# A change to a kernel

A Trainium2 kernel in raw Bass. Each change is traced through the code before it is run; then its result is given, and at the end why.

## The inputs

The reference program's inputs, by name, type and shape:

~~~text
L0_attn_x: float32 [2, 1024, 128]
L0_attn_W_in: float32 [128, 128]
L0_attn_W_k: float32 [256, 128]
L0_attn_W_v: float32 [256, 128]
L0_attn_W_q: float32 [256, 128]
L0_attn_W_beta: float32 [256, 128]
L0_attn_b_beta: float32 [8, 32]
L0_attn_W_out: float32 [128, 256]
L0_ffn_Wqkv: float32 [6, 128, 3072]
L0_ffn_q_scale: float32 [6, 64]
L0_ffn_k_scale: float32 [6, 64]
L0_ffn_Wo: float32 [6, 1024, 128]
L0_ffn_ln_g: float32 [6, 128]
L0_ffn_ln_b: float32 [6, 128]
L0_ffn_W1: float32 [6, 128, 682]
L0_ffn_b1: float32 [6, 682]
L0_ffn_W2: float32 [6, 341, 128]
L0_ffn_b2: float32 [6, 128]
~~~

## The kernel

This version passes the check below. Parts that the changes do not touch are left out, as marked.

~~~python
from contextlib import ExitStack
from functools import partial
import numpy as np
import concourse.bass as bass
from concourse import mybir
F32 = mybir.dt.float32
I32 = mybir.dt.int32
U32 = mybir.dt.uint32
ALU = mybir.AluOpType
ACT = mybir.ActivationFunctionType
AX_X = mybir.AxisListType.X
P = 128
DIM = 128
LAYERS = 6
HEADS, DH = 16, 64
WIN = 32
INNER = HEADS * DH
PAIRS = HEADS // 2
FF = int(DIM * 4 * 2 / 3)
RH, RN = 8, 32
RG = RH * RN // P
UNROLL, BLOCK = 8, 4
FF_CUTS = [(0, 128), (128, 256), (256, FF)]
LN_EPS = 1e-5
BANK = 512
RSQRT_MAGIC = float(0x5F3759DF)
ORDER = [("turnq", 0), ("turnk", 0), ("scorea", 0), ("scoreb", 0), ("turnq", 1), ("turnk", 1), ("mask", 0),
         ("prob", 0), ("scorea", 1), ("scoreb", 1), ("load", 0), ("q", 0), ("k", 0),
         ("mask", 1), ("pturna", 0), ("pturnb", 0), ("prob", 1), ("pva", 0), ("pvb", 0), ("v", 0), ("wo", 0),
         ("sumsq", 0), ("norm", 0), ("load", 1), ("q", 1), ("k", 1),
         ("ln", 0), ("cent", 0), ("cosine", 0), ("rope", 0), ("var", 0), ("pturna", 1), ("pturnb", 1), ("pva", 1),
         ("pvb", 1), ("v", 1), ("wo", 1),
         ("up", 0), ("ln", 1), ("cent", 1), ("sumsq", 1), ("norm", 1), ("var", 1), ("gate", 0), ("gturn", 0), ("up", 1),
         ("down", 0), ("gate", 1), ("gturn", 1), ("cosine", 1), ("rope", 1), ("down", 1)]
AHEAD = ("load", "q", "k", "sumsq", "norm", "cosine", "rope", "v")
RING_USES = {"turnq": 2, "turnk": 2, "q": 2, "k": 2, "pturna": 2, "pturnb": 2, "v": 2}
def ring_offsets(order):
    at, out = 0, {}
    for name, b in order:
        if name in RING_USES:
            out[name, b] = at
            at += RING_USES[name]
    return out, at
FIRST = [s for s in ORDER if s[0] in AHEAD]
RING_AT, RING_N = ring_offsets(ORDER)
RING_AT0, RING_N0 = ring_offsets(FIRST)
ARENA = 23360
def build(nc, x, tables, mask, ident_in, spread_in, W_in, W_k, W_v, W_q, W_beta, b_beta, W_out,
          Wqkv, q_scale, k_scale, Wo, ln_g, ln_b, W1, b1, W2, b2, out, layers=LAYERS, phases=2):
    B, T, _ = x.shape
    POS = T // P
    SLOTS = POS * B
    ITERS = layers * POS
    A_N, B_N = 2 * (ITERS + 1), 2 * ITERS
    X_N = SLOTS + B_N
    X_BASE = [0, X_N + SLOTS]
    R_N = RING_N0 + RING_N * ITERS
    with ExitStack() as ctx:
        def sb(name, shape, dt=F32):
            return ctx.enter_context(nc.sbuf_tensor(name, shape, dt))
        def sem(name):
            return ctx.enter_context(nc.semaphore(name))
        arena = sb("arena", [P, ARENA])
        def carver(start=0):
            at = [start]
            def cut(shape):
                n = int(np.prod(shape[1:]))
                a, at[0] = at[0], at[0] + n
                assert at[0] <= ARENA, at[0]
                v = arena[0:shape[0], a:a + n]
                if len(shape) == 2:
                    return v
                names = "abcde"[:len(shape) - 1]
                return v.rearrange(f"p ({' '.join(names)}) -> p {' '.join(names)}",
                                   **dict(zip(names[1:], shape[2:])))
            cut.at = at
            return cut
        ffn, rec = carver(), carver()
        x_in = sb("x_in", [P, SLOTS, DIM])
        x_tok = sb("x_tok", [P, SLOTS, DIM])
        wqkv = sb("wqkv", [DIM, 2, 3 * INNER])
        wo = sb("wo", [P, 2, PAIRS, DIM])
        w1 = sb("w1", [DIM, 2, 2 * FF])
        w2 = sb("w2", [P, 2, 3, DIM])
# ... lines 85 to 125 left out
        GR = B * RG
# ... lines 127 to 151 left out
        gate = carver(rec.at[0])([P, T, GR])
        ring = [ctx.enter_context(nc.psum_tensor(f"ring{j}", [P, BANK], F32)) for j in range(2)]
        psS = ctx.enter_context(nc.psum_tensor("psS", [P, 2 * BANK], F32))
        psO = ctx.enter_context(nc.psum_tensor("psO", [P, 2 * BANK], F32))
        psM = [ctx.enter_context(nc.psum_tensor(f"psM{j}", [P, BANK], F32)) for j in range(2)]
# ... lines 157 to 168 left out
        chunk_out = sem("chunk_out")
        qn_ready = sem("qn_ready")
        rt_ready = sem("rt_ready")
        rs_ready = sem("rs_ready")
        rot_ready = sem("rot_ready")
# ... lines 174 to 207 left out
        q_spread = sem("q_spread")
# ... lines 209 to 221 left out
        W_DMAS = 14
        C_DMAS = 5
        CONSTS = 8
        LINKS = {"sumsq": 4, "norm": 1 + 12, "cosine": 1, "mask": 1, "prob": 2, "var": 1 + 12}
        links_at, links_n = {}, 0
        for step in ORDER:
            links_at[step] = links_n
            links_n += LINKS.get(step[0], 0)
        links_at0, links_n0 = {}, 0
        for step in FIRST:
            links_at0[step] = links_n0
            links_n0 += LINKS.get(step[0], 0)
        LN_LINKS = 3 + 12
        D_N = LN_LINKS + links_n0 + links_n * ITERS
        D_BASE = [0, D_N + LN_LINKS]
        def nA(ph, i1, b):
            return i1 * 2 + (A_N * ph + b)
        def nB(ph, i, b):
            return i * 2 + (B_N * ph + b)
        def ring_base(ph, i):
            return i * RING_N + (R_N * ph + RING_N0)
        def earlier(name, step):
            return sum(s[0] == name for s in ORDER[:ORDER.index(step)])
        def loads_of(ph, l):
            return l * (16 * W_DMAS) + 16 * W_DMAS * (layers * ph + 1)
        def slot_of(i, b):
            return (i % POS) * B + b
        def par(i):
            return (i // POS) % 2
        kq_dram = nc.dram_tensor("kq_dram", [2, 4, T, GR, RN], F32, kind="Internal").ap()
        R_ITERS = T // UNROLL
        HALVES = UNROLL // BLOCK
        BCOLS = BLOCK * GR * RN
        QCOLS = GR * RN
        N_PIECES = [3, SLOTS // 4, SLOTS // 4, RG * SLOTS // 4, RG * SLOTS // 4, SLOTS]
        PIECE = [sum(N_PIECES[:n]) for n in range(len(N_PIECES) + 1)]
        R_DMAS = 8
        STORES = SLOTS // 2 * 2 * RG
        def wait_apart(eng, *waits):
            values = [(sem_, v if isinstance(v, int) else eng.snap(v)) for sem_, v in waits]
            eng.wait_ge(consts, CONSTS)
            for sem_, v in values:
                eng.wait_ge(sem_, v)
        def ffn_over(eng):
            eng.wait_ge(fin, 1)
            eng.wait_ge(rot_ready, A_N)
            eng.wait_ge(v_rest, 16 * A_N)
            eng.wait_ge(chunk_out, R_N)
        START = 1
        early = {nc.tensor: (y_done, y2_done, ub_done), nc.scalar: (oT_ready, fs_ready, keys_ready),
                 nc.vector: (s_read, p_ready, gate_ready, arg_ready),
                 nc.gpsimd: (qp_ready,)}
        block = ctx.enter_context(nc.Block())
        @block.sync
        def _(sp):
            def load_layer(l, half):
                def put(dst, src):
                    sp.dma_start(dst, src).then_inc(in_w, 16)
                at, ly = bass.ds(half, 1), bass.ds(l, 1)
                put(wqkv[:, at, :], Wqkv[ly].rearrange("l d n -> d l n"))
                put(wo[:, at, :, :].rearrange("p s k n -> p (s k) n"), Wo[ly].rearrange("l (k p) n -> p (l k) n", p=P))
                put(w1[:, at, :], W1[ly].rearrange("l d n -> d l n"))
                for j, (a, z) in enumerate(FF_CUTS):
# ... lines 285 to 292 left out
            def v_shift(ph, i1, b, rb, first=False):
                n = nA(ph, i1, b)
                if first and ph == 0:
                    sp.wait_ge(consts, CONSTS)
                else:
                    sp.wait_ge(pv_done, nB(ph, i1 - 1, b) + 1)
                sp.dma_start(v_sh[0:WIN, b, :], v_al[P - WIN:P, b, :]).then_inc(v_edge, 16)
                sp.wait_ge(chunk_out, rb + 2)
                sp.dma_start(v_sh[WIN:P, b, :], v_al[0:P - WIN, b, :]).then_inc(v_rest, 16)
            for b in range(B):
                sp.dma_start(x_in[:, b::B, :], x[b].rearrange("(s t) d -> t s d", t=P)).then_inc(in_x, 16)
            sp.dma_start(ident[:, :], ident_in).then_inc(in_const, 16)
            sp.dma_start(rope_base[:, :, :, :], tables).then_inc(in_const, 16)
            sp.dma_start(masks[:, :, :], mask).then_inc(in_const, 16)
            with nc.allow_non_contiguous_dma("a few columns"):
                sp.dma_start(gcol[:, :], ln_g[0:layers].rearrange("l d -> d l")).then_inc(in_const, 16)
                sp.dma_start(bcol[:, :], ln_b[0:layers].rearrange("l d -> d l")).then_inc(in_const, 16)
            load_layer(0, 0)
            def recurrence():
# ... lines 312 to 329 left out
                kq_rows = kq_dram.rearrange("a h t g j -> h a (t g j)")
                def load(it):
                    sp.dma_start(kq_in[:, bass.ds(it % 2, 1), :, :].rearrange("h r a n -> h (r a) n"),
                                 kq_rows[:, :, bass.ds((it % R_ITERS) * (UNROLL * GR * RN), UNROLL * GR * RN)]).then_inc(in_kq, 16)
                sp.wait_ge(kq_stored, 16 * 2 * STORES)
                load(0)
                with sp.Fori(0, R_ITERS) as it:
                    sp.wait_ge(q_spread, it * HALVES + 1)
                    sp.wait_ge(in_kq, it * 16 + 16)
                    load(it + 1)
            for ph in range(phases):
                if ph:
                    recurrence()
                    sp.wait_ge(fin, 2)
                for step in FIRST:
                    if step[0] == "v":
                        v_shift(ph, 0, step[1], R_N * ph + RING_AT0[step], first=True)
                with sp.Fori(0, layers) as l:
                    sp.wait_ge(y2_done, l * (2 * POS) + B_N * ph + START)
                    load_layer((l + 1) % layers, (l + 1) % 2)
                    with sp.Fori(0, POS) as p:
                        i = l * POS + p
                        for step in ORDER:
                            if step[0] == "v":
                                v_shift(ph, i + 1, step[1], ring_base(ph, i) + RING_AT[step])
            sp.wait_ge(fin, 2 * phases - 1)
            for b in range(B):
                sp.dma_start(out[b].rearrange("(s t) d -> t s d", t=P), x_in[:, b::B, :]).then_inc(s_out, 16)
            sp.wait_ge(s_out, 16 * B)
        @block.gpsimd
        def _(pool):
            def rope(ph, i1, b, rb, first=False):
                n = nA(ph, i1, b)
                if b == 0:
                    pool.wait_ge(in_w, loads_of(ph, i1 // POS))
                    if not first:
                        pool.wait_ge(rot_ready, nA(ph, i1 - 1, 0) + 1)
                    elif ph:
                        pool.wait_ge(rot_ready, nA(ph, 0, 0))
                        pool.wait_ge(rs_ready, nA(ph, 0, 0) * 4)
                    pool.tensor_tensor(rope_tab[:, bass.ds(i1 % 2, 1)], rope_base[:, bass.ds(i1 % POS, 1)],
                                       scales[:, bass.ds(par(i1), 1)], ALU.mult).then_inc(rt_ready, 1)
                    pool.wait_ge(rt_ready, i1 + (ITERS + 1) * ph + 1)
                wait_apart(pool, (qn_ready, n + 1), *([] if first and ph == 0 and b == 0 else [(rot_ready, n)]))
                h = DH // 2
                src = qk[:, b, :].rearrange("p (t h d) -> p t h d", t=2, d=DH)
                dst = rot[:, :].rearrange("p (t h d) -> p t h d", t=2, d=DH)
                for a, z in ((0, h), (h, DH)):
                    for t in range(2):
                        tab = rope_tab[:, bass.ds(i1 % 2, 1), 2 + t, a:z].broadcast_to([P, HEADS, h])
                        pool.tensor_tensor(dst[:, t, :, a:z], src[:, t, :, h - a:DH - a], tab,
                                           ALU.mult).then_inc(rs_ready, 1)
            for signal in early[nc.gpsimd]:
                pool.sem_inc(signal, START)
            pool.memset(ones[:, :], 1.0).then_inc(consts, 1)
            pool.memset(kT[:, :, :, :], 0.0).then_inc(consts, 1)
# ... lines 386 to 399 left out
                def query(s):
                    pool.tensor_tensor(qprod[:, s % 2, :, :], hist[:, (s + BLOCK) % UNROLL, :, 0:RN], queries[:, s % 2, :, :],
                                       ALU.mult).then_inc(qp_ready, 1)
# ... lines 403 to 416 left out
                    query(s % UNROLL)
            for ph in range(phases):
                if ph:
                    recurrence()
                for step in FIRST:
                    if step[0] == "cosine":
                        rope(ph, 0, step[1], 0, first=True)
                with pool.Fori(0, layers) as l:
                    with pool.Fori(0, POS) as p:
                        i = l * POS + p
                        for step in ORDER:
                            if step[0] == "cosine":
                                rope(ph, i + 1, step[1], 0)
        @block.tensor
        def _(pe):
            def ring_chunk(u, rb, c, emit):
                if not isinstance(rb, int) or rb + c >= 2:
                    pe.wait_ge(chunk_out, rb + (c - 1))
                emit(ring[(u + c) % 2]).then_inc(ring_full, 1)
            def turn(ph, i, b, rb, u, first=False, part=0):
                pe.wait_ge(rot_ready, nA(ph, i, b) + 1)
                for c in range(2):
                    def emit(bank):
                        for j in range(4):
                            at = (8 * part + 4 * c + j) * P
                            ins = pe.transpose(bank[:, j * P:(j + 1) * P], qk[:, b, at:at + P], ident[:, :])
                        return ins
                    ring_chunk(u, rb, c, emit)
            def score(ph, i, b, rb, u, first=False, part=0):
                if part == 0:
                    wait_apart(pe, (chunk_out, rb_of(ph, i, ("turnk", b)) + 2),
                               (s_read, nB(ph, i, b) + START))
                for k in range(PAIRS // 2 * part, PAIRS // 2 * (part + 1)):
                    for w in range(P // WIN):
                        for e in range(2):
                            at = e * BANK + k * 2 * WIN
                            ins = pe.matmul(psS[w * WIN:(w + 1) * WIN, at:at + 2 * WIN],
                                            qT[e * DH:(e + 1) * DH, b, k, w * WIN:(w + 1) * WIN],
                                            kT[e * DH:(e + 1) * DH, b, k, w * WIN:(w + 2) * WIN],
                                            start=True, stop=True)
                if part == 1:
                    ins.then_inc(s_done, 1)
            def load(ph, i1, b, rb, u, first=False):
                n = nA(ph, i1, b)
                pe.wait_ge(x_copied, n + 1)
                if first:
                    pe.wait_ge(x_done, X_BASE[ph] + SLOTS)
                else:
                    pe.wait_ge(x_done, i1 * 2 + (X_BASE[ph] + SLOTS - 4 + b + 1))
                pe.transpose(psM[b][:, 0:P], xcur[:, b, :], ident[:, :]).then_inc(x_turned, 1)
            def project(ph, i1, b, rb, u, chunks, col):
                pe.wait_ge(xs_ready, nA(ph, i1, b) + 1)
                pe.wait_ge(in_w, loads_of(ph, i1 // POS))
                for c in range(chunks):
                    at = col + c * BANK
                    ring_chunk(u, rb, c, lambda bank: pe.matmul(
                        bank[:, :], xs[:, b, 0:P], wqkv[:, bass.ds(par(i1), 1), at:at + BANK], start=True, stop=True))
            def q_proj(ph, i1, b, rb, u, first=False):
                project(ph, i1, b, rb, u, 2, 0)
            def k_proj(ph, i1, b, rb, u, first=False):
                project(ph, i1, b, rb, u, 2, INNER)
            def v_proj(ph, i1, b, rb, u, first=False):
                project(ph, i1, b, rb, u, 2, 2 * INNER)
            def pturn(ph, i, b, rb, u, first=False, part=0):
                pe.wait_ge(p_ready, nB(ph, i, b) + 1 + START)
                for c in range(2):
                    def emit(bank):
                        for j in range(4):
                            ins = pe.transpose(bank[:, j * P:(j + 1) * P], p_pad[:, 8 * part + 4 * c + j, :], ident[:, :])
                        return ins
                    ring_chunk(u, rb, c, emit)
            def psO_free(ph, i, step):
                pe.wait_ge(oT_ready, nB(ph, i, 0) + earlier("pvb", step) + START)
                pe.wait_ge(gate_ready, nB(ph, i, 0) + earlier("up", step) + START)
            def pv(ph, i, b, rb, u, first=False, part=0):
                pe.wait_ge(chunk_out, rb_of(ph, i, ("pturnb" if part else "pturna", b)) + 2)
                pe.wait_ge(v_edge, (nA(ph, i, b) + 1) * 16)
                pe.wait_ge(v_rest, (nA(ph, i, b) + 1) * 16)
                pe.wait_ge(ub_ready, i // POS + (layers * ph + 1))
                if part == 0:
                    psO_free(ph, i, ("pva", b))
                o = psO[:, :].rearrange("p (k a w q) -> p k a w q", k=PAIRS, a=2, w=2)
                pr = pT[:, :, :].rearrange("p h (a w q) -> p h a w q", a=2, w=2)
# ... lines 500 to 507 left out
            def out_proj(ph, i, b, rb, u, first=False):
                pe.wait_ge(oT_ready, nB(ph, i, b) + 1 + START)
                pe.wait_ge(xs_ready, nA(ph, i + 1, b) + 1)
                for k in range(PAIRS):
                    ins = pe.matmul(psM[b][:, 0:DIM], oT[:, k, :], wo[:, bass.ds(par(i), 1), k, :],
                                    start=(k == 0), stop=(k == PAIRS - 1))
                ins.then_inc(y_done, 1)
            def ln(ph, i, b, rb, u, first=False):
                pe.wait_ge(xmid_ready, nB(ph, i, b) + 1)
                pe.transpose(psM[b][:, 0:P], xmid[:, b, :], ident[:, :]).then_inc(m_turned, 1)
            def cent(ph, i, b, rb, u, first=False):
                pe.wait_ge(fs_ready, nB(ph, i, b) + 1 + START)
                pe.matmul(psM[b][:, 0:P], center[:, :], fs[:, b, 0:P], start=True, stop=True).then_inc(c_done, 1)
            def var(ph, i, b, rb, u, first=False):
                pe.wait_ge(c_ready, nB(ph, i, b) + 1)
                pe.matmul(psM[b][:, 0:1], csq[:, b, :], mean_col[:, :], start=True, stop=True).then_inc(var_done, 1)
            def up(ph, i, b, rb, u, first=False):
                psO_free(ph, i, ("up", b))
                for j in range(2):
                    ins = pe.matmul(psO[:, j * BANK:j * BANK + FF], cg[:, b, :],
                                    w1[:, bass.ds(par(i), 1), j * FF:(j + 1) * FF], start=True, stop=True)
                ins.then_inc(up_done, 1)
            def gturn(ph, i, b, rb, u, first=False):
                pe.wait_ge(g_ready, nB(ph, i, b) + 1)
                for j, (a, z) in enumerate(FF_CUTS):
                    ins = pe.transpose(psM[b][0:z - a, j * P:(j + 1) * P], ag[:, b, a:z], ident[:, :])
                ins.then_inc(g_turned, 1)
            def down(ph, i, b, rb, u, first=False):
                pe.wait_ge(gT_ready, nB(ph, i, b) + 1)
                for j, (a, z) in enumerate(FF_CUTS):
                    pe.matmul(psM[b][:, 0:DIM], gT[0:z - a, j, :], w2[0:z - a, bass.ds(par(i), 1), j, :],
                              start=(j == 0), stop=False)
                pe.matmul(psM[b][:, 0:DIM], ones[0:1, :], b2r[0:1, bass.ds(par(i), 1), :],
                          start=False, stop=True).then_inc(y2_done, 1)
            steps = {"turnq": turn, "turnk": partial(turn, part=1), "scorea": score, "scoreb": partial(score, part=1),
                     "load": load, "q": q_proj, "k": k_proj, "v": v_proj, "pturna": pturn,
                     "pturnb": partial(pturn, part=1), "pva": pv, "pvb": partial(pv, part=1), "wo": out_proj, "ln": ln, "cent": cent, "var": var, "up": up, "gturn": gturn,
                     "down": down}
            def rb_of(ph, i, step):
                return ring_base(ph, i) + RING_AT[step]
            def recurrence():
                ffn_over(pe)
                pe.wait_ge(in_r, 16 * R_DMAS)
                def piece(u, emit):
                    if u >= 2:
                        pe.wait_ge(piece_out, u - 1)
                    emit(ring[u % 2]).then_inc(piece_full, 1)
                def turned(srcs):
                    def emit(bank):
                        for j, src in enumerate(srcs):
                            ins = pe.transpose(bank[:, j * P:(j + 1) * P], src, ident[:, :])
                        return ins
                    return emit
# ... lines 561 to 579 left out
                def spread_block(a, it, hb, bank):
                    return pe.matmul(bank[:, :], spread[:, :],
                                     kq_in[:, bass.ds(it % 2, 1), a, hb * BCOLS:(hb + 1) * BCOLS],
                                     start=True, stop=True)
# ... lines 584 to 589 left out
                with pe.Fori(0, R_ITERS) as it:
                    for hb in range(HALVES):
# ... lines 592 to 594 left out
                        spread_block(0, it + 1, hb, ring[hb]).then_inc(k_spread, 1)
                        nxt, nb = (it, 1) if hb == 0 else (it + 1, 0)
                        pe.wait_ge(q_copied, (it * HALVES + (hb + 1)) * BLOCK + 1)
                        spread_block(1, nxt, nb, psM[nb]).then_inc(q_spread, 1)
# ... lines 599 to 610 left out
            for ph in range(phases):
                if ph:
                    recurrence()
                for step in FIRST:
                    if step[0] in steps:
                        at = RING_AT0.get(step, 0)
                        steps[step[0]](ph, 0, step[1], R_N * ph + at, at, first=True)
                with pe.Fori(0, layers) as l:
# ... lines 619 to 621 left out
                    pe.wait_ge(gate_ready, l * (2 * POS) + B_N * ph + START)
                    for j in range(2):
                        half = bass.ds(l % 2, 1)
                        dst = psO[:, j * BANK:j * BANK + FF]
                        pe.matmul(dst, bbc[:, :], w1[:, half, j * FF:(j + 1) * FF], start=True, stop=False)
                        ins = pe.matmul(dst, ones[0:1, :], b1r[0:1, half, j * FF:(j + 1) * FF], start=False, stop=True)
                    ins.then_inc(ub_done, 1)
                    with pe.Fori(0, POS) as p:
                        i = l * POS + p
                        for step in ORDER:
                            if step[0] in steps:
                                at = RING_AT.get(step, 0)
                                i_of = i + 1 if step[0] in AHEAD else i
                                steps[step[0]](ph, i_of, step[1], ring_base(ph, i) + at, at)
        @block.scalar
        def _(act):
            def copy(dst, src, scale=1.0):
                return act.activation(dst, src, ACT.Copy, scale=scale)
            def carry_in(dst, b, p_at, sem_):
                copy(dst[DIM // 2:DIM, b, 0:1],
                     dst[DIM // 2:DIM, b, bass.ds((P + 1) - (p_at + POS - 1) // POS, 1)]).then_inc(sem_, 1)
            def shift_in(dst, b, bank, sem_):
                half = DIM // 2
                copy(dst[0:half, b, 0:P], bank[0:half, 0:P])
                copy(dst[half:DIM, b, 1:P + 1], bank[half:DIM, 0:P]).then_inc(sem_, 1)
            def load(ph, i1, b, rb, first=False):
                n = nA(ph, i1, b)
                act.wait_ge(x_done, i1 * 2 + (X_BASE[ph] + b + 1))
                if not (first and ph == 0):
                    act.wait_ge(x_turned, n - 1)
                copy(xcur[:, b, :], x_tok[:, bass.ds(slot_of(i1, b), 1), :]).then_inc(x_copied, 1)
                if not (first and ph == 0):
                    act.wait_ge(xs_ready, n - 1)
                carry_in(xs, b, i1 % POS, xs_carry)
                act.wait_ge(x_turned, n + 1)
                act.wait_ge(xs_carry, n + 1)
                shift_in(xs, b, psM[b], xs_ready)
            def qk_out(ph, i1, b, rb, first=False, part=0):
                n = nA(ph, i1, b)
                if not (first and ph == 0):
                    act.wait_ge(rot_ready, n - 1)
                for c in range(2):
                    at, bank = part * INNER + c * BANK, ring[(rb[1] + c) % 2]
                    act.wait_ge(ring_full, rb[0] + (c + 1))
                    copy(qk[:, b, at:at + BANK], bank[:, :])
                    act.activation(scr[:, b, at:at + BANK], bank[:, :], ACT.Square).then_inc(chunk_out, 1)
            def v_out(ph, i1, b, rb, first=False):
                act.wait_ge(v_edge, (nA(ph, i1, b) + 1) * 16)
                for c in range(2):
                    act.wait_ge(ring_full, rb[0] + (c + 1))
                    copy(v_al[:, b, c * BANK:(c + 1) * BANK], ring[(rb[1] + c) % 2][:, :]).then_inc(chunk_out, 1)
            def turn(ph, i, b, rb, first=False, part=0):
                if part == 1:
                    copy(kT[:, b, :, 0:WIN],
                         kT[:, b, :, bass.ds((P + WIN) - ((i % POS + POS - 1) // POS) * WIN, WIN)]).then_inc(tail_copied, 1)
                    act.wait_ge(tail_copied, nB(ph, i, b) + 1)
                for c in range(2):
                    act.wait_ge(ring_full, rb[0] + (c + 1))
                    src = ring[(rb[1] + c) % 2][:, :].rearrange("p (j t) -> p j t", t=P)
                    dst = (kT if part else qT)[:, b, 4 * c:4 * c + 4, part * WIN:part * WIN + P]
                    copy(dst, src).then_inc(chunk_out, 1)
            def soft(ph, i, b, rb, first=False):
                act.wait_ge(sub_done, nB(ph, i, b) + 1)
                act.activation(sm[:, :, :], sm[:, :, :], ACT.Exp).then_inc(exp_done, 1)
            def pturn(ph, i, b, rb, first=False, part=0):
                for c in range(2):
                    act.wait_ge(ring_full, rb[0] + (c + 1))
                    src = ring[(rb[1] + c) % 2][:, :].rearrange("p (j t) -> p j t", t=P)
                    copy(pT[:, 8 * part + 4 * c:8 * part + 4 * c + 4, :], src).then_inc(chunk_out, 1)
            def pv(ph, i, b, rb, first=False):
                act.wait_ge(pv_done, nB(ph, i, b) + 1)
                act.wait_ge(y_done, nB(ph, i, b) + START)
                copy(oT[:, :, :], psO[:, :].rearrange("p (k t) -> p k t", t=P)).then_inc(oT_ready, 1)
            def ln(ph, i, b, rb, first=False):
                n = nB(ph, i, b)
                act.wait_ge(fs_ready, n + START)
                carry_in(fs, b, i % POS, fs_carry)
                act.wait_ge(m_turned, n + 1)
                act.wait_ge(fs_carry, n + 1)
                shift_in(fs, b, psM[b], fs_ready)
            def cent(ph, i, b, rb, first=False):
                act.wait_ge(c_done, nB(ph, i, b) + 1)
                act.activation(csq[:, b, :], psM[b][:, 0:P], ACT.Square)
                copy(cg[:, b, :], psM[b][:, 0:P], gcol[:, bass.ds(i // POS, 1)]).then_inc(c_ready, 1)
            def up(ph, i, b, rb, first=False):
                act.wait_ge(gate_ready, nB(ph, i, b) + 1 + START)
                act.activation(ag[:, b, FF:2 * FF], ag[:, b, FF:2 * FF], ACT.Gelu).then_inc(gelu_done, 1)
            def gturn(ph, i, b, rb, first=False):
                act.wait_ge(g_turned, nB(ph, i, b) + 1)
                act.wait_ge(y2_done, nB(ph, i, 0) + earlier("down", ("gturn", b)) + START)
                last = FF_CUTS[-1][1] - FF_CUTS[-1][0]
                copy(gT[:, 0:2, :], psM[b][:, 0:2 * P].rearrange("p (j t) -> p j t", t=P))
                copy(gT[0:last, 2, :], psM[b][0:last, 2 * P:3 * P]).then_inc(gT_ready, 1)
# ... lines 715 to 718 left out
            def recurrence():
                ffn_over(act)
                def piece(u):
                    act.wait_ge(piece_full, u + 1)
                    return ring[u % 2]
# ... lines 724 to 747 left out
                def keys_out(n_of, it, hb, first=False):
                    act.wait_ge(k_spread, n_of + 1)
                    if not first:
                        act.wait_ge(arg_ready, (n_of - 1) * (2 * BLOCK) + START)
                    ks = slice(hb * BLOCK, (hb + 1) * BLOCK)
                    copy(keys[:, ks, :, 0:RN].rearrange("p t g j -> p (t g) j"), ring[hb][:, :].rearrange("p (n j) -> p n j", j=RN))
                    copy(keys[:, ks, :, RN],
                         v_neg[:, bass.ds(it * UNROLL + hb * BLOCK, BLOCK), :]).then_inc(keys_ready, 1)
                def queries_out(n_of, hb, k):
                    if k == 0:
                        act.wait_ge(q_spread, n_of + 1)
                    copy(queries[:, k % 2, :, :].rearrange("p g j -> p (g j)"),
                         psM[1 - hb][:, k * QCOLS:(k + 1) * QCOLS]).then_inc(q_copied, 1)
# ... lines 761 to 780 left out
                act.wait_ge(in_kq, 16 * (R_ITERS + 1))
                act.activation(gate, sq[:, SQ_0:, :], ACT.Sigmoid).then_inc(gate_r, 1)
            for signal in early[nc.scalar]:
                act.sem_inc(signal, START)
            act.wait_ge(consts, CONSTS)
            for ph in range(phases):
                if ph:
                    recurrence()
                for step in FIRST:
                    if step[0] in steps:
                        at = RING_AT0.get(step, 0)
                        steps[step[0]](ph, 0, step[1], (R_N * ph + at, at), first=True)
                with act.Fori(0, layers) as l:
                    act.wait_ge(ub_done, l + layers * ph + START)
                    act.activation(bbc[:, :], ones[:, :], ACT.Copy, scale=bcol[:, bass.ds(l, 1)]).then_inc(bb_ready, 1)
                    act.wait_ge(ub_done, l + (layers * ph + 1) + START)
                    act.wait_ge(gate_ready, l * (2 * POS) + B_N * ph + START)
                    copy(up_bias[:, :].rearrange("p (j f) -> p j f", j=2),
                         psO[:, :].rearrange("p (j f) -> p j f", j=2)[:, :, 0:FF]).then_inc(ub_ready, 1)
                    with act.Fori(0, POS) as p:
                        i = l * POS + p
                        for step in ORDER:
                            if step[0] in steps:
                                at = RING_AT.get(step, 0)
                                i_of = i + 1 if step[0] in AHEAD else i
                                steps[step[0]](ph, i_of, step[1], (ring_base(ph, i) + at, at))
        @block.vector
        def _(dv):
            chain = [0, 0]
            chain_sem = [dve]
            def link(ins):
                chain[1] += 1
                ins.then_inc(chain_sem[0], 1)
                dv.wait_ge(chain_sem[0], chain[0] + chain[1])
            def rsqrt(dst, src, n, nt=nt):
                y, t, h = nt[:, 0, 0:n], nt[:, 1, 0:n], nt[:, 2, 0:n]
                link(dv.tensor_scalar(t.bitcast(U32), src.bitcast(U32), 1, None, ALU.logical_shift_right))
                link(dv.tensor_scalar(y.bitcast(I32), t.bitcast(I32), -1.0, RSQRT_MAGIC, ALU.mult, ALU.add))
                link(dv.tensor_scalar(h, src, -0.5, None, ALU.mult))
                for r in range(3):
                    link(dv.tensor_tensor(t, y, y, ALU.mult))
                    link(dv.tensor_tensor(t, t, h, ALU.mult))
                    link(dv.scalar_tensor_tensor(out=dst if r == 2 else y, in0=t, scalar=1.5, in1=y,
                                                 op0=ALU.add, op1=ALU.mult))
            def sumsq(ph, i1, b, rb, first=False):
                for c in range(4):
                    dv.wait_ge(chunk_out, rb[c // 2] + (c % 2 + 1))
                    ins = dv.tensor_reduce(ss[:, b, 8 * c:8 * c + 8],
                                           scr[:, b, c * BANK:(c + 1) * BANK].rearrange("p (h d) -> p h d", d=DH),
                                           AX_X, ALU.add)
                    link(ins)
            def norm(ph, i1, b, rb, first=False):
                link(dv.tensor_scalar(ss[:, b, :], ss[:, b, :], 1e-24, None, ALU.max))
                rsqrt(ss[:, b, :], ss[:, b, :], 2 * HEADS)
                q = qk[:, b, :].rearrange("p (h d) -> p h d", d=DH)
                dv.tensor_tensor(q, q, ss[:, b, :].unsqueeze(2).broadcast_to([P, 2 * HEADS, DH]),
                                 ALU.mult).then_inc(qn_ready, 1)
            def cosine(ph, i1, b, rb, first=False):
                n = nA(ph, i1, b)
                dv.wait_ge(rt_ready, i1 + ((ITERS + 1) * ph + 1))
                dv.wait_ge(qn_ready, n + 1)
                for t in range(2):
                    tab = rope_tab[:, bass.ds(i1 % 2, 1), t, :].broadcast_to([P, HEADS, DH])
                    cols = slice(t * INNER, (t + 1) * INNER)
                    ins = dv.tensor_tensor(scr[:, b, cols].rearrange("p (h d) -> p h d", d=DH),
                                           qk[:, b, cols].rearrange("p (h d) -> p h d", d=DH), tab, ALU.mult)
                link(ins)
            def rope(ph, i1, b, rb, first=False):
                n = nA(ph, i1, b)
                dv.wait_ge(rs_ready, (n + 1) * 4)
                dv.tensor_tensor(qk[:, b, :], scr[:, b, :], rot[:, :], ALU.add).then_inc(rot_ready, 1)
            def mask_(ph, i, b, rb, first=False):
                n = nB(ph, i, b)
                dv.wait_ge(s_done, n + 1)
                dv.wait_ge(p_ready, n + START)
                hd = sm[:, :, :]
                dv.tensor_tensor(hd, psS[:, :].rearrange("p (h j) -> p h j", j=2 * WIN),
                                 masks[:, bass.ds((i % POS + POS - 1) // POS, 1), :].broadcast_to([P, HEADS, 2 * WIN]),
                                 ALU.add).then_inc(s_read, 1)
                dv.wait_ge(s_read, n + 1 + START)
                link(dv.tensor_reduce(mx[:, :], hd, AX_X, ALU.max))
                dv.tensor_tensor(hd, hd, mx[:, :].unsqueeze(2).broadcast_to([P, HEADS, 2 * WIN]),
                                 ALU.subtract).then_inc(sub_done, 1)
            def prob(ph, i, b, rb, first=False):
                hd = sm[:, :, :]
                dv.wait_ge(exp_done, nB(ph, i, b) + 1)
                link(dv.tensor_reduce(rl[:, :], hd, AX_X, ALU.add))
                link(dv.reciprocal(rl[:, :], rl[:, :]))
                if b == 0:
                    dv.wait_ge(ring_full, ring_base(ph, i) + (RING_AT["pturnb", 1] + 2 - RING_N))
                else:
                    dv.wait_ge(ring_full, ring_base(ph, i) + (RING_AT["pturnb", 0] + 2))
                half = P // 2
                for a, z in ((0, half), (half, P)):
# ... lines 875 to 879 left out
            def out_proj(ph, i, b, rb, first=False):
                dv.wait_ge(y_done, nB(ph, i, b) + 1 + START)
                dv.tensor_tensor(xmid[:, b, :], psM[b][:, 0:DIM], x_tok[:, bass.ds(slot_of(i, b), 1), :].squeeze(1),
                                 ALU.add).then_inc(xmid_ready, 1)
            def var(ph, i, b, rb, first=False):
                dv.wait_ge(var_done, nB(ph, i, b) + 1)
                link(dv.tensor_scalar(rstd[:, b:b + 1], psM[b][:, 0:1], LN_EPS, None, ALU.add))
                rsqrt(rstd[:, b:b + 1], rstd[:, b:b + 1], 1)
            def up(ph, i, b, rb, first=False):
                n = nB(ph, i, b)
                dv.wait_ge(up_done, n + 1)
                for j in range(2):
                    ins = dv.scalar_tensor_tensor(out=ag[:, b, j * FF:(j + 1) * FF], in0=psO[:, j * BANK:j * BANK + FF],
                                                  scalar=rstd[:, b:b + 1], in1=up_bias[:, j * FF:(j + 1) * FF],
                                                  op0=ALU.mult, op1=ALU.add)
                ins.then_inc(gate_ready, 1)
            def gate_mul(ph, i, b, rb, first=False):
                dv.wait_ge(gelu_done, nB(ph, i, b) + 1)
                dv.tensor_tensor(ag[:, b, 0:FF], ag[:, b, 0:FF], ag[:, b, FF:2 * FF], ALU.mult).then_inc(g_ready, 1)
            def down(ph, i, b, rb, first=False):
                dv.wait_ge(y2_done, nB(ph, i, b) + 1 + START)
                dv.tensor_tensor(x_tok[:, bass.ds(slot_of(i, b), 1), :].squeeze(1), psM[b][:, 0:DIM], xmid[:, b, :],
                                 ALU.add).then_inc(x_done, 1)
            steps = {"sumsq": sumsq, "norm": norm, "cosine": cosine, "rope": rope, "mask": mask_, "prob": prob,
                     "wo": out_proj, "var": var, "up": up, "gate": gate_mul, "down": down}
            def run(step, ph, i, rb, base, first=False):
                chain[0], chain[1] = base, 0
                steps[step[0]](ph, i, step[1], rb, first)
                assert chain[1] == LINKS.get(step[0], 0), (step, chain[1])
# ... lines 909 to 921 left out
            def recurrence():
# ... lines 923 to 942 left out
                def query_sum(t, s):
                    dv.wait_ge(qp_ready, t + START)
                    dv.tensor_reduce(sq[:, bass.ds(t, 1), :].rearrange("p t g -> p (t g)"), qprod[:, s % 2, :, :],
                                     AX_X, ALU.add).then_inc(sq_ready, 1)
                of_seq = [slice(b * RG, (b + 1) * RG) for b in range(B)]
                def product(b, s, state_at):
                    dv.wait_ge(state, state_at)
                    dv.tensor_tensor(prod[:, b, :, :], hist[:, (s - 1) % UNROLL, of_seq[b], :],
                                     keys[:, s % UNROLL, of_seq[b], :], ALU.mult).then_inc(rdve, 1)
                def product_sum(b, at):
                    dv.wait_ge(rdve, at)
                    dv.tensor_reduce(nd[:, b, :], prod[:, b, :, :], AX_X, ALU.add).then_inc(rdve, 1)
                def update(b, s, at):
                    dv.wait_ge(rdve, at)
                    dv.tensor_tensor(upd[:, b, :, :], keys[:, s, of_seq[b], 0:RN],
                                     nd[:, b, :].unsqueeze(2).broadcast_to([P, RG, RN]), ALU.mult).then_inc(parts[b], 1)
                def argument(b, at):
                    dv.wait_ge(parts[b], at)
                    dv.tensor_tensor(arg[:, b, :, :], decay[:, b, :, :], upd[:, b, :, :],
                                     ALU.subtract).then_inc(arg_ready, 1)
# ... lines 963 to 986 left out
                chain[0], chain[1] = base + per * T, 0
                g1, s1 = gate.rearrange("p t g -> p (t g)"), sq[:, SQ_0:, :].rearrange("p t g -> p (t g)")
                dv.wait_ge(gate_r, 1)
                link(dv.tensor_tensor(g1, g1, s1, ALU.mult))
# ... lines 991 to 1001 left out
            for ph in range(phases):
                if ph:
                    recurrence()
                layernorm(ph, D_BASE[ph])
                base0 = D_BASE[ph] + LN_LINKS
                for step in FIRST:
                    if step[0] in steps:
                        rb = [R_N * ph + RING_AT0[n, step[1]] for n in "qk"]
                        run(step, ph, 0, rb, base0 + links_at0[step], first=True)
                with dv.Fori(0, layers) as l:
                    with dv.Fori(0, POS) as p:
                        i = l * POS + p
                        for step in ORDER:
                            if step[0] in steps:
                                i_of = i + 1 if step[0] in AHEAD else i
                                rb = [ring_base(ph, i) + RING_AT[n, step[1]] for n in "qk"]
                                run(step, ph, i_of, rb, i * links_n + (base0 + links_n0 + links_at[step]))
                dv.wait_ge(x_done, X_BASE[ph] + X_N)
                dv.scalar_tensor_tensor(out=x_in[:, :, :].rearrange("p s d -> p (s d)"),
                                        in0=x_tok[:, :, :].rearrange("p s d -> p (s d)"), scalar=0.5,
                                        in1=x_in[:, :, :].rearrange("p s d -> p (s d)"),
                                        op0=ALU.mult, op1=ALU.add).then_inc(fin, 1)
                dv.wait_ge(fin, 2 * ph + 1)
def rope_tables(n):
    half = np.arange(0, DH, 2, dtype=np.float32)
    inv_freq = (np.float32(1.0) / np.power(np.float32(10000.0), half / np.float32(DH))).astype(np.float32)
    t = np.arange(n, dtype=np.float32)
# ... lines 1029 to 1037 left out
    tabs = np.stack([qk_scale * cos * scale, cos / scale, qk_scale * sin * scale, sin / scale], 1)
    return np.ascontiguousarray(tabs.reshape(n // P, P, 4, DH).transpose(1, 0, 2, 3)).astype(np.float32)
def window_masks():
    q = np.arange(P)
    c = np.arange(2 * WIN)[None, :]
    far = (c > (q % WIN)[:, None] + WIN) | (c < (q % WIN)[:, None])
    edge = far | ((q < WIN)[:, None] & (c < WIN))
    return (np.stack([edge, far], 1) * -np.finfo(np.float32).max).astype(np.float32)
def spread_matrix():
    return np.repeat(np.eye(P // RN, dtype=np.float32), RN, axis=1)
def kernel(**inputs):
    import concourse.bacc as bacc
# ... lines 1050 to 1055 left out
    arrays["tables"] = rope_tables(shape[1])
    arrays["mask"] = window_masks()
    arrays["ident_in"] = np.eye(P, dtype=np.float32)
    arrays["spread_in"] = spread_matrix()
    nc = bacc.Bacc("TRN2", target_bir_lowering=False, num_devices=1)
    aps = {n.removeprefix("attn_").removeprefix("ffn_"):
           nc.dram_tensor(f"in_{n}", a.shape, mybir.dt.from_np(a.dtype), kind="ExternalInput").ap()
           for n, a in arrays.items()}
    out = nc.dram_tensor("out_x", shape, F32, kind="ExternalOutput").ap()
# ... lines 1065 to 1068 left out
~~~

## The check

Each version is built for the chip and then run in the instruction-level simulator with its race detector on. The run must end, and the outputs must be finite and agree with the reference within bounds. A version can fail by a data race, a semaphore race, a deadlock, NaN or inf, wrong values, a read of memory that it has not written, or a refusal by the build. The simulator fills memory that was never written with NaN and refuses most reads of bytes that still belong to an earlier tile.

## Change 1, to the kernel above

~~~diff
--- before.py
+++ after.py
@@ -24,15 +24,9 @@
 LN_EPS = 1e-5
 BANK = 512
 RSQRT_MAGIC = float(0x5F3759DF)
-ORDER = [("turnq", 0), ("turnk", 0), ("scorea", 0), ("scoreb", 0), ("turnq", 1), ("turnk", 1), ("mask", 0),
-         ("prob", 0), ("scorea", 1), ("scoreb", 1), ("load", 0), ("q", 0), ("k", 0),
-         ("mask", 1), ("pturna", 0), ("pturnb", 0), ("prob", 1), ("pva", 0), ("pvb", 0), ("v", 0), ("wo", 0),
-         ("sumsq", 0), ("norm", 0), ("load", 1), ("q", 1), ("k", 1),
-         ("ln", 0), ("cent", 0), ("cosine", 0), ("rope", 0), ("var", 0), ("pturna", 1), ("pturnb", 1), ("pva", 1),
-         ("pvb", 1), ("v", 1), ("wo", 1),
-         ("up", 0), ("ln", 1), ("cent", 1), ("sumsq", 1), ("norm", 1), ("var", 1), ("gate", 0), ("gturn", 0), ("up", 1),
-         ("down", 0), ("gate", 1), ("gturn", 1), ("cosine", 1), ("rope", 1), ("down", 1)]
+ORDER = [('turnq', 0), ('turnk', 0), ('scorea', 0), ('scoreb', 0), ('cosine', 1), ('rope', 1), ('turnq', 1), ('turnk', 1), ('mask', 0), ('prob', 0), ('scorea', 1), ('scoreb', 1), ('load', 0), ('q', 0), ('k', 0), ('mask', 1), ('pturna', 0), ('pturnb', 0), ('prob', 1), ('pva', 0), ('pvb', 0), ('v', 0), ('wo', 0), ('sumsq', 0), ('norm', 0), ('load', 1), ('q', 1), ('k', 1), ('ln', 0), ('cent', 0), ('cosine', 0), ('rope', 0), ('var', 0), ('pturna', 1), ('pturnb', 1), ('pva', 1), ('pvb', 1), ('v', 1), ('wo', 1), ('up', 0), ('ln', 1), ('cent', 1), ('sumsq', 1), ('norm', 1), ('var', 1), ('gate', 0), ('gturn', 0), ('up', 1), ('down', 0), ('gate', 1), ('gturn', 1), ('down', 1)]
 AHEAD = ("load", "q", "k", "sumsq", "norm", "cosine", "rope", "v")
+LATE = (("cosine", 1), ("rope", 1))
 RING_USES = {"turnq": 2, "turnk": 2, "q": 2, "k": 2, "pturna": 2, "pturnb": 2, "v": 2}
 def ring_offsets(order):
     at, out = 0, {}
@@ -41,7 +35,9 @@
             out[name, b] = at
             at += RING_USES[name]
     return out, at
-FIRST = [s for s in ORDER if s[0] in AHEAD]
+def ahead(step):
+    return step[0] in AHEAD and step not in LATE
+FIRST = [s for s in ORDER if ahead(s)]
 RING_AT, RING_N = ring_offsets(ORDER)
 RING_AT0, RING_N0 = ring_offsets(FIRST)
 ARENA = 23360
@@ -52,6 +48,7 @@
     SLOTS = POS * B
     ITERS = layers * POS
     A_N, B_N = 2 * (ITERS + 1), 2 * ITERS
+    C_N = 2 * ITERS + 1
     X_N = SLOTS + B_N
     X_BASE = [0, X_N + SLOTS]
     R_N = RING_N0 + RING_N * ITERS
@@ -238,6 +235,8 @@
             return i1 * 2 + (A_N * ph + b)
         def nB(ph, i, b):
             return i * 2 + (B_N * ph + b)
+        def nC(ph, i, b):
+            return i * 2 + (C_N * ph + b)
         def ring_base(ph, i):
             return i * RING_N + (R_N * ph + RING_N0)
         def earlier(name, step):
@@ -264,7 +263,7 @@
                 eng.wait_ge(sem_, v)
         def ffn_over(eng):
             eng.wait_ge(fin, 1)
-            eng.wait_ge(rot_ready, A_N)
+            eng.wait_ge(rot_ready, C_N)
             eng.wait_ge(v_rest, 16 * A_N)
             eng.wait_ge(chunk_out, R_N)
         START = 1
@@ -359,14 +358,14 @@
         @block.gpsimd
         def _(pool):
             def rope(ph, i1, b, rb, first=False):
-                n = nA(ph, i1, b)
+                n = nC(ph, i1, b)
                 if b == 0:
                     pool.wait_ge(in_w, loads_of(ph, i1 // POS))
                     if not first:
-                        pool.wait_ge(rot_ready, nA(ph, i1 - 1, 0) + 1)
+                        pool.wait_ge(rot_ready, nC(ph, i1 - 1, 0) + 1)
                     elif ph:
-                        pool.wait_ge(rot_ready, nA(ph, 0, 0))
-                        pool.wait_ge(rs_ready, nA(ph, 0, 0) * 4)
+                        pool.wait_ge(rot_ready, nC(ph, 0, 0))
+                        pool.wait_ge(rs_ready, nC(ph, 0, 0) * 4)
                     pool.tensor_tensor(rope_tab[:, bass.ds(i1 % 2, 1)], rope_base[:, bass.ds(i1 % POS, 1)],
                                        scales[:, bass.ds(par(i1), 1)], ALU.mult).then_inc(rt_ready, 1)
                     pool.wait_ge(rt_ready, i1 + (ITERS + 1) * ph + 1)
@@ -426,7 +425,7 @@
                         i = l * POS + p
                         for step in ORDER:
                             if step[0] == "cosine":
-                                rope(ph, i + 1, step[1], 0)
+                                rope(ph, i + 1 if ahead(step) else i, step[1], 0)
         @block.tensor
         def _(pe):
             def ring_chunk(u, rb, c, emit):
@@ -434,7 +433,7 @@
                     pe.wait_ge(chunk_out, rb + (c - 1))
                 emit(ring[(u + c) % 2]).then_inc(ring_full, 1)
             def turn(ph, i, b, rb, u, first=False, part=0):
-                pe.wait_ge(rot_ready, nA(ph, i, b) + 1)
+                pe.wait_ge(rot_ready, nC(ph, i, b) + 1)
                 for c in range(2):
                     def emit(bank):
                         for j in range(4):
@@ -444,7 +443,8 @@
                     ring_chunk(u, rb, c, emit)
             def score(ph, i, b, rb, u, first=False, part=0):
                 if part == 0:
-                    wait_apart(pe, (chunk_out, rb_of(ph, i, ("turnk", b)) + 2),
+                    turned = max(RING_AT["turnq", b], RING_AT["turnk", b]) + 2
+                    wait_apart(pe, (chunk_out, ring_base(ph, i) + turned),
                                (s_read, nB(ph, i, b) + START))
                 for k in range(PAIRS // 2 * part, PAIRS // 2 * (part + 1)):
                     for w in range(P // WIN):
@@ -631,7 +631,7 @@
                         for step in ORDER:
                             if step[0] in steps:
                                 at = RING_AT.get(step, 0)
-                                i_of = i + 1 if step[0] in AHEAD else i
+                                i_of = i + 1 if ahead(step) else i
                                 steps[step[0]](ph, i_of, step[1], ring_base(ph, i) + at, at)
         @block.scalar
         def _(act):
@@ -659,7 +659,7 @@
             def qk_out(ph, i1, b, rb, first=False, part=0):
                 n = nA(ph, i1, b)
                 if not (first and ph == 0):
-                    act.wait_ge(rot_ready, n - 1)
+                    act.wait_ge(rot_ready, nC(ph, i1, b) - 1)
                 for c in range(2):
                     at, bank = part * INNER + c * BANK, ring[(rb[1] + c) % 2]
                     act.wait_ge(ring_full, rb[0] + (c + 1))
@@ -802,7 +802,7 @@
                         for step in ORDER:
                             if step[0] in steps:
                                 at = RING_AT.get(step, 0)
-                                i_of = i + 1 if step[0] in AHEAD else i
+                                i_of = i + 1 if ahead(step) else i
                                 steps[step[0]](ph, i_of, step[1], (ring_base(ph, i) + at, at))
         @block.vector
         def _(dv):
@@ -836,7 +836,7 @@
                 dv.tensor_tensor(q, q, ss[:, b, :].unsqueeze(2).broadcast_to([P, 2 * HEADS, DH]),
                                  ALU.mult).then_inc(qn_ready, 1)
             def cosine(ph, i1, b, rb, first=False):
-                n = nA(ph, i1, b)
+                n = nC(ph, i1, b)
                 dv.wait_ge(rt_ready, i1 + ((ITERS + 1) * ph + 1))
                 dv.wait_ge(qn_ready, n + 1)
                 for t in range(2):
@@ -846,7 +846,7 @@
                                            qk[:, b, cols].rearrange("p (h d) -> p h d", d=DH), tab, ALU.mult)
                 link(ins)
             def rope(ph, i1, b, rb, first=False):
-                n = nA(ph, i1, b)
+                n = nC(ph, i1, b)
                 dv.wait_ge(rs_ready, (n + 1) * 4)
                 dv.tensor_tensor(qk[:, b, :], scr[:, b, :], rot[:, :], ALU.add).then_inc(rot_ready, 1)
             def mask_(ph, i, b, rb, first=False):
@@ -1013,7 +1013,7 @@
                         i = l * POS + p
                         for step in ORDER:
                             if step[0] in steps:
-                                i_of = i + 1 if step[0] in AHEAD else i
+                                i_of = i + 1 if ahead(step) else i
                                 rb = [ring_base(ph, i) + RING_AT[n, step[1]] for n in "qk"]
                                 run(step, ph, i_of, rb, i * links_n + (base0 + links_n0 + links_at[step]))
                 dv.wait_ge(x_done, X_BASE[ph] + X_N)
~~~

### Trace

1. The diff, hunk by hunk.
- `ORDER`: `("cosine", 1)` and `("rope", 1)` move from the end of an iteration to just before `("turnq", 1)`. They touch scr, qk, rot, rope_tab, qn_ready, rs_ready and rot_ready.
- `LATE` and `ahead`: those two steps leave `FIRST` and run with `i` instead of `i + 1`.
- `C_N = 2 * ITERS + 1` and `nC`: a new count for the ropes.
- `ffn_over`: rot_ready is awaited at C_N.
- Pool `rope`: `n = nC(...)`, used for qn_ready, rot_ready and rs_ready. Its loop index follows `ahead`.
- PE: `turn` waits on rot_ready by nC; `score` takes the later of turnq and turnk on the ring; the dispatch index follows `ahead`.
- Scalar `qk_out`: rot_ready at nC - 1; dispatch.
- Vector `cosine` and `rope`: `n = nC(...)`; dispatch.

2. Ring numbering. `RING_USES` has no cosine or rope, and the order of its members is unchanged, so RING_AT and RING_AT0 keep their values. In `score`, turnk follows turnq for both b, so `max(...) + 2` equals the old value. This closes at once.

3. Chain counts. `LINKS["cosine"]` is 1. `links_n0` loses one because `FIRST` loses `("cosine", 1)`, and `links_n` still counts it. `D_N = LN_LINKS + links_n0 + links_n * ITERS` is formed from the same lists, and `run` uses the same bases, so the printed chain values stay consistent. What recurrence adds is partly left out.

4. How many ropes occur per phase? `FIRST` runs rope 0 once. Each trip runs rope 1 with i, then rope 0 with i+1. The sequence is (0,0), (0,1), (1,0), ..., (ITERS-1,1), (ITERS,0), which is 2*ITERS+1 = C_N. Index 2i+b matches it, so rot_ready reaches C_N and rs_ready 4*C_N per phase. `ffn_over` at C_N can be met.

5. Deadlock at the first trip of phase 0? Pool's rope (0,1) waits qn_ready >= 2 and rot_ready >= 1. Norm 0 and norm 1 are both in `FIRST`, and rope (0,0) gives the 1. Vector's `rope` waits rs_ready >= 8, which Pool posts. PE `turn` for b=1 waits rot_ready >= 2, which Vector's rope gives before its mask 0. PE's scores for b=0 stand before that wait and do not depend on it. No cycle.

6. Does `qk_out` overwrite scr or qk too early? For i1 = i+1, b=1 it waits for 2i+2 ropes, which includes rope (i,1), the last reader of scr[:,1]. For b=0 it waits for 2i+1, which includes rope (i,0). The transposes of qk precede through Scalar's own `turn`, which waits ring_full. In phase 1, b=0, the wait is C_N-1, one short of rope (ITERS,0), but Scalar's `ffn_over` has waited rot_ready >= C_N. Closed.

7. rope_tab has two halves. For i1, Pool waits rot_ready at nC(i1-1,0)+1 = 2*i1-1. The last use of the same half is rope (i1-2,1), index 2*i1-3, count 2*i1-2. Closed. rt_ready still gets ITERS+1 per phase, since b=0 runs for i1 = 0..ITERS.

8. Who increments qn_ready, and how often? Only `norm`: `ALU.mult).then_inc(qn_ready, 1)`. Is norm 1 late too? `LATE` holds only cosine and rope, so norm 1 stays in `FIRST` and still runs with i+1. Per phase that is 2 + 2*ITERS = A_N, one more than C_N: the last norm (ITERS,1) has no cosine.

9. The waits on it are `wait_apart(pool, (qn_ready, n + 1), ...)` and `dv.wait_ge(qn_ready, n + 1)`, with n now from nC. In phase 0, nC equals nA, so norm (i,b) is increment 2i+b+1 and the wait is exact, on the first trip, a middle one and the last. In phase 1, norm (i,b) is increment A_N+2i+b+1, while the wait asks for C_N+2i+b+1 = A_N+2i+b. It is one short everywhere.

10. With layers = 6 and, for example, POS = 2: ITERS = 12, A_N = 26, C_N = 25. At the start of phase 1, qn_ready stands at 26 from phase 0. Pool's rope (0,0) has n = 25 and waits qn_ready >= 26, already met. Norm (0,0) of phase 1 would make it 27.

11. Does another wait of Pool order it behind that norm? It has in_w, rot_ready >= nC(1,0,0) = 25, rs_ready >= 100, its own rt_ready, consts, and rot_ready >= 25 again. All concern phase 0, loads or Pool itself. None follows Scalar's copy into qk[:, 0, :] or norm's multiply in phase 1. Pool therefore reads qk[:, 0, :] while Scalar's `qk_out` or Vector's `norm` may write it. Lines of recurrence are left out, but recurrence runs before the `FIRST` loop on every engine and so likely does not wait for a phase 1 norm.

12. Does the loop heal it? At a middle trip of phase 1, rope (i+1,0) on Pool waits for the count of norm (i,1), finished a trip earlier, plus rot_ready through rope (i,1) at the trip's top. Norm (i+1,0) comes much later, so Pool again reads qk[:, 0] unordered. For b=1 the count reached is that of norm (i,0), but rot_ready through rope (i,0) does not cover norm (i,1) either.

13. Vector's `cosine` has the same short wait. For b=0, norm's multiply has no `link` between it and `cosine`, so its only completion wait there is qn_ready. The Trainium skill's Vector engine page states that DRAIN does not make a same-engine read-after-write safe without a semaphore. That is a second, weaker exposure beside Pool's cross-engine read.

14. Weighing: phase 0 traces clean on the printed lines, and phase 1 runs by the default `phases=2`; the call in kernel is left out. The missing order between norm or `qk_out` and Pool's reads of qk holds on every schedule, and wrong values would only be its consequence. A semaphore race fits less well, because one engine increments qn_ready in order. No wait is too high, so a hang is not expected. The forecast is a data race on qk at the start of the second phase.

Verdict before the run: it fails with a data race (chance of passing: 4 in 100).

### Result

The version failed with a data race.

~~~text
RaceCondition: Single-core race (core 0)
WRITE(arena) without proper synchronization with prior op READ(arena) which is PE instruction #15497, but this WRITE is only synchronized with PE instructions through #15495.
Prior Instruction I-2049 :  PE Matmult out=[dt.float32@psM0_set:[[512, 128], [1, 512]]] in=[dt.float32@arena_set:R[PE_tmp_2047][[23360, 4], [1, 512]], dt.float32@arena_set+9602:[[23360, 4], [1, 128]]] start_tensor_calc=True stop_tensor_calc=True tile_size=(32, 128) tile_position=(0, 0)  update:S[q_spread]++1
Current Instruction I-1005 :  PL TensorTensor out=[dt.float32@arena_set+9472:[[23360, 128], [64, 16], [1, 32]]] in=[dt.float32@arena_set+1312:[[23360, 128], [64, 16], [1, 32]], dt.float32@rope_tab_set+192:[[512, 128], [0, 16], [1, 32]]] op=AluOpType.mult  update:S[rs_ready]++1
~~~

## Trying a fix

Steps 9 to 11 found the short qn_ready wait. Here Pool's TensorTensor writing arena+9472 (`rs_ready`) escapes the phase 1 norm and so PE's recurrence read at arena+9602 (`q_spread`), #15497, beyond #15495. Both consumers, Pool's `rope` and Vector's `cosine` (step 13), must count qn_ready by nA.

~~~diff
--- before.py
+++ after.py
@@ -370,5 +370,5 @@
                                        scales[:, bass.ds(par(i1), 1)], ALU.mult).then_inc(rt_ready, 1)
                     pool.wait_ge(rt_ready, i1 + (ITERS + 1) * ph + 1)
-                wait_apart(pool, (qn_ready, n + 1), *([] if first and ph == 0 and b == 0 else [(rot_ready, n)]))
+                wait_apart(pool, (qn_ready, nA(ph, i1, b) + 1), *([] if first and ph == 0 and b == 0 else [(rot_ready, n)]))
                 h = DH // 2
                 src = qk[:, b, :].rearrange("p (t h d) -> p t h d", t=2, d=DH)
@@ -837,5 +837,5 @@
                                  ALU.mult).then_inc(qn_ready, 1)
             def cosine(ph, i1, b, rb, first=False):
-                n = nC(ph, i1, b)
+                n = nA(ph, i1, b)
                 dv.wait_ge(rt_ready, i1 + ((ITERS + 1) * ph + 1))
                 dv.wait_ge(qn_ready, n + 1)
~~~

In phase 1 both waits now name norm (i,b) itself. That norm follows sumsq, chunk_out and PE's q and k matmuls, which PE issues after its recurrence. Every awaited norm stands before its rope, so no cycle appears, and phase 0 keeps its values. The rope counts stay on nC. The remaining risk is a hidden second fault in phase 1 or in left-out recurrence lines that still count ropes by A_N. Chance of passing: 88 in 100.

The patched version passed the check.

The run confirms that the two hunks together remove the reported race and bring up no further fault; it was not run on a chip. It tests neither hunk alone, so the one in `cosine` is not proven. The patch cures the fault: both readers now wait for their own norm. It gives up no valid overlap. Of the two lines it replaces, the change had written only `n = nC(ph, i1, b)` in `cosine`; Pool's line took the wrong index through its new `n`. The move and the rope counts stay.

## Why change 1 failed

A wait must count what its own producer adds, by the code's counts: `norm` goes by nA, the ropes by nC. Before the change, nA ordered Pool behind a phase 1 projection queued after PE's recurrence. The Trainium skill's TensorE page says matmuls complete in program order.

A chip could be harmed: by the code's waits, Pool may read qk before phase 1's projection or norm (not run), though the result of the matmul whose `spread` operand is overwritten here is likely unused.

The trace in hindsight. The forecast was right, through steps 8 to 10.

Step 14, "a data race on qk": the reported pair is Pool's write of `rot` over PE's read of `spread`. The cause is the same; the trace never tested `rot` against the recurrence's arena. By the code's waits the qk pair is unordered too, but no run reported it.

The counts of steps 4, 6, 7 and 12 hold. Step 13's second exposure is real in the code, and the patched version closes it with nA in `cosine`. Steps 3 and 11 rested partly on recurrence's left-out lines; step 10's POS = 2 was an example.

To carry over. When a change gives one semaphore a new count per phase, check every wait using that index against what its own producer adds per phase. Where arena space is reused, also check which wait ordered the new phase behind the old readers.
